# A change to a kernel

A Trainium2 kernel in raw Bass. Each change is traced through the code before it is run; then its result is given, and at the end why.

## The inputs

The reference program's inputs, by name, type and shape:

~~~text
x: float32 [4, 256, 256]
fside_BxS2xS2_0: float32 [4, 256, 256]
ctx_1024: float32 [4, 256, 128]
L0_attn_w_kv_a: float32 [256, 320]
L0_attn_q_a_gamma: float32 [192]
L0_attn_w_qb: float32 [192, 3072]
L0_attn_kv_a_gamma: float32 [64]
L0_attn_w_kvb: float32 [64, 4096]
L0_attn_w_o: float32 [2048, 256]
L0_ffn_router_w: float32 [32, 256]
L0_ffn_e_bias: float32 [32]
L0_ffn_W_gate: float32 [32, 256, 128]
L0_ffn_W_up: float32 [32, 256, 128]
L0_ffn_W_down: float32 [32, 128, 256]
L0_ffn_shared_gate: float32 [256, 256]
L0_ffn_shared_up: float32 [256, 256]
L0_ffn_shared_down: float32 [256, 256]
~~~

## The kernel

This version passes the check below. Parts that the changes do not touch are left out, as marked.

~~~python
from contextlib import ExitStack
import concourse.bass as bass
from concourse import mybir
ALU = mybir.AluOpType
ACT = mybir.ActivationFunctionType
AX = mybir.AxisListType
F32 = mybir.dt.float32
BF16 = mybir.dt.bfloat16
U32 = mybir.dt.uint32
P = 128
B, S, D = 4, 256, 256
NT = B * S // P
NJ = S // P
KD = D // P
NH, DN, DR, DV, QL, KL = 16, 128, 64, 128, 192, 64
DQK = KL + DR
HC = 4
GH = 4
NHU = B * NH
E, TOPK, NG, TKG = 32, 4, 8, 3
EG = E // NG
CAP = 40
SLOTS = E * CAP
NS = SLOTS // P
XG = 4
NG_E = E // XG
XR = 64
I = 128
WE = 2 * KD * I + D
SM_SCALE = 1.0 / float(DN + DR) ** 0.5
EPS_LN, EPS_RMS, EPS_Q, QMAX = 1e-5, 1e-6, 1e-6, 127.0
ROUND = 12582912.0
NOSLOT = 4096.0
BANK_S, BANK_PT, BANK_O, BANK_Q, BANK_W = 0, 2, 3, 4, 5
NBANK = 8
PT_DVE = 0
NW = NBANK - BANK_W
C_ID, C_MASK, C_TRI, C_COS, C_SIN, C_I32, C_I8, C_SLOT0 = 0, 128, 256, 384, 512, 640, 672, 680
NCONST = 712
SLOTS_A, SLOTS_B, SLOTS_C = 9, 10, 5
NHOME = SLOTS_A + SLOTS_B + SLOTS_C
CROSS_AND_ROUTE = (
    ("x_stats", 0), ("x_norm", 2), ("x_T", 4), ("x_smooth", 2), ("x_scale", 1), ("x_back", 4), ("x_qscale", 1),
    ("x_round", 2), ("x_qT", 4), ("x_mm", 3), ("x_tanh", 1), ("x_gate", 1), ("x_smooth2", 2), ("x_scale2", 1),
    ("x_back2", 4), ("x_qscale2", 1), ("x_round2", 2), ("x_qT2", 4), ("x_mm2", 3), ("r_stats", 0), ("r_norm", 2),
    ("r_T", 4), ("r_logit", 3), ("r_groups", 1), ("r_best", 1), ("r_choose", 1), ("r_weights", 1), ("r_pos", 4),
    ("r_slots", 1)) + tuple((f"scatter{i}", 4) for i in range(NJ * TOPK))
def plan():
    places = [[] for _ in range(4 * NHU + 200)]
    steps = [("setup",), ("ln1_stats", 0), ("ln1_norm", 0), ("hT", 0), ("hT", 1), ("fused", 0), ("fused", 1),
             ("prepT", 0), ("latents", 0), ("prepT", 1), ("latents", 1), ("latT", 0), ("prepM", 0),
             ("prepT", 2), ("latT", 1), ("prepT", 3), ("prepT", 4), ("prepM", 1), ("prepT", 5), ("prepT", 6),
             ("prepM", 2), ("prepT", 7), ("ln1_stats", 1), ("ln1_norm", 1), ("prepM", 3)]
    for p, at in ((4, 0), (5, 3), (6, 9), (7, 13)):
        places[at].append(("prepT", 2 * p))
        places[at + 1].append(("prepT", 2 * p + 1))
        places[at + 3].append(("prepM", p))
    for b, at in ((1, 6), (2, 36), (3, 50)):
        if b > 1:
            places[at - 4].append(("ln1_stats", b))
            places[at - 2].append(("ln1_norm", b))
        for t in (2 * b, 2 * b + 1):
            for kind, gap in (("hT", 0), ("fused", 2), ("latents", 5), ("latT", 8)):
                places[at + gap].append((kind, t))
            at += 5
    units = [(NJ * b + j, c) for b in range(B) for c in range(NH // HC) for j in range(NJ)]
    ahead = 3
    for u in units[:ahead]:
        steps += [("q",) + u, ("rope",) + u, ("qT",) + u]
    for b in range(B):
        at = 4 * (NH * (b + 1) + 3) + 2 if b < B - 1 else 4 * NHU
        places[at].append(("y", 2 * b))
        places[at + 2].append(("y_add", 2 * b))
        places[at + 4].append(("y", 2 * b + 1))
        places[at + 5].append(("y_add", 2 * b + 1))
        at += 2
        at += 4
        for kind, gap in CROSS_AND_ROUTE:
            at += gap if b < B - 1 else min(gap, 2)
            places[at].append(("scatter", b, int(kind[-1])) if kind[:-1] == "scatter" else (kind, b))
        places[4 * (NH * b + (15 if b else 2)) + 3].append(("wx", b))
    places[4 * 5 + 1].append(("rwT",))
    for i in range(3):
        places[4 * (6 + i) + 1].append(("shT", i))
    steps += [("attention",)]
    for hn in range(NHU):
        steps.append(("scores", hn))
        steps += places[4 * hn]
        if hn >= 2:
            steps.append(("probsT", hn - 2))
        steps += places[4 * hn + 1]
        u = hn // 2 + ahead
        if u < len(units) and hn % 2 == 0:
            steps.append(("q",) + units[u])
        steps += places[4 * hn + 2]
        if u < len(units) and hn % 2 == 0:
            steps.append(("rope",) + units[u])
        if hn >= 4 and hn % 2 == 0:
            steps.append(("pv", hn // 2 - 2))
        steps += places[4 * hn + 3]
        if u < len(units) and hn % 2 == 1:
            steps.append(("qT",) + units[u])
    steps += [("probsT", NHU - 2), ("pv", NHU // 2 - 2), ("probsT", NHU - 1), ("pv", NHU // 2 - 1), ("tail",)]
    fill = [(f"s{i}", bb) for bb in range(B - 1) for i in range(2)]
    at = 0
    for i, place in enumerate(places[4 * NHU:]):
        steps += place
        at += 1
        if i > 20 and i % 7 == 0 and fill:
            steps.append(fill.pop(0))
    assert not fill
    steps += [("s0", B - 1), ("s1", B - 1)]
    steps += [("xpT", i) for i in range(NS // 2)]
    for g in range(NG_E + 2):
        if g < NG_E:
            steps.append(("gate_up", g))
        if 0 < g <= NG_E:
            steps.append(("hidT", g - 1))
        if g > 1:
            steps.append(("down", g - 2))
    for t in range(NT):
        steps.append(("combine", t))
    return steps
ITEMS = {
    "hT": [("hT", 1)], "fused": [("fused", 1)], "latT": [("latT", 1)],
    "prepT": [("prepT", 1)], "prepM": [("prepM", 1)],
    "q": [("q", 1)], "qT": [("qT", 1)], "y": [("y", 1)],
    "wx": [("fsT", 1), ("cxT", 1)], "rwT": [("rwT", 1)], "shT": [("shT", 1)],
    "x_T": [("xT", 1)], "x_back": [("xs", 1), ("ws", 1)], "x_qT": [("xqT", 1), ("xb", 1)],
    "x_mm": [("h1", 1)], "x_back2": [("as", 1)], "x_qT2": [("aqT", 1), ("wb", 1)], "x_mm2": [("h2", 1)],
    "r_T": [("h3T", 1)], "r_logit": [("logit", 1)], "r_pos": [("pos", 1)],
    "s0": [("sg", 1), ("su", 1)], "s1": [("sd", 1)],
    "xpT": [("xpT", 1)], "gate_up": [("gu", 1)], "hidT": [("hidT", 1)], "down": [("dn", 1)],
}
class Ring:
    def __init__(self, steps):
        self.at = {}
        filled, emptied, n = [0] * NBANK, [0] * NBANK, 0
        ring = list(range(NBANK))
        self.before_attention = None
        for step in steps:
            if step[0] == "attention":
                self.before_attention = list(emptied)
                ring = list(range(BANK_W, NBANK))
            elif step[0] == "tail":
                ring = list(range(NBANK))
            for name, empties in ITEMS.get(step[0], []):
                if name in ("q", "qT"):
                    k = BANK_Q
                else:
                    k = ring[n % len(ring)]
                    n += 1
                self.at[(name,) + step[1:]] = (k, emptied[k], filled[k] + 1, emptied[k] + empties)
                filled[k] += 1
                emptied[k] += empties
def decoder_layer(nc, x, fside, ctx_w, w_kv_a, q_gamma, w_qb, kv_gamma, w_kvb, w_o, router_w, e_bias,
                  w_gate, w_up, w_down, sh_gate, sh_up, sh_down, consts, out):
    steps = plan()
    ring = Ring(steps)
    xp_dram = nc.dram_tensor("expert_rows", (SLOTS, D), F32, kind="Internal").ap()
    y_dram = nc.dram_tensor("expert_out", (E * XR, D), F32, kind="Internal").ap()
    with ExitStack() as stack:
        def sb(name, shape, dt=F32):
            return stack.enter_context(nc.sbuf_tensor(name, shape, dt))
        def sem(name):
            return stack.enter_context(nc.semaphore(name))
        psum = stack.enter_context(nc.psum_tensor("psum", [P, NBANK, 512], F32))
# ... lines 168 to 179 left out
        bias_e = sb("e_bias", [P, E])
        w_mo = sb("w_folded_out", [P, NH // 2, D])
        fs = sb("fside", [P, B, 2, D])
        cx = sb("ctx", [P, B, 2, I])
        rwT = sb("router_wT", [P, KD, E])
        shT = sb("shared_wT", [P, 3, KD, D])
        reg_a = sb("region_a", [P, 6912])
        reg_b = sb("region_b", [P, 8192])
# ... lines 188 to 193 left out
        qT = reg_b[:, 4096:6144].rearrange("p (c h t) -> p c h t", c=2, h=HC)
        wf0 = reg_c[:, 0:2048].rearrange("p (h m) -> p h m", h=NH)
        wf1 = reg_c[0:64, 2048:4096].rearrange("p (h m) -> p h m", h=NH)
        oT = reg_g[:, :].rearrange("p (b i t) -> p b i t", b=2, i=NH // 2)
        xpT = reg_g[:, 0:KD * (SLOTS + XR - CAP)].rearrange("p (k s) -> p k s", k=KD)
# ... lines 199 to 204 left out
        def home(e):
            s = e % NHOME
            if s < SLOTS_A:
                r, o = reg_a, s * WE
            elif s < SLOTS_A + SLOTS_B:
                r, o = reg_b, (s - SLOTS_A) * WE
            else:
                r, o = reg_c, (s - SLOTS_A - SLOTS_B) * WE
            return r[:, o:o + WE]
        def gate_up_of(e):
            return home(e)[:, 0:2 * KD * I].rearrange("p (k m) -> p k m", k=KD)
        def down_of(e):
            return home(e)[:, 2 * KD * I:WE]
# ... lines 218 to 221 left out
        probsT = reg_t[:, 1152:2688].rearrange("p (u q) -> p u q", u=4)
# ... lines 223 to 261 left out
        h3T = sb("h_moeT", [P, B, KD, S])
# ... lines 263 to 291 left out
        sg = {n: sem(n) for n in names}
# ... lines 293 to 296 left out
        def c_(o, n):
            return cst[:, o:o + n]
        ident = c_(C_ID, P)
        def bank(item):
            return psum[:, ring.at[item][0], :]
        def wait_empty(eng, item):
            k, before, _, _ = ring.at[item]
            if before:
                eng.wait_ge(bank_emptied[k], before)
        def wait_filled(eng, item):
            k, _, filled, _ = ring.at[item]
            eng.wait_ge(bank_filled[k], filled)
        def wait_emptied(eng, item):
            k, _, _, after = ring.at[item]
            eng.wait_ge(bank_emptied[k], after)
        def fills(ins, item):
            ins.then_inc(bank_filled[ring.at[item][0]], 1)
        def empties(ins, item):
            ins.then_inc(bank_emptied[ring.at[item][0]], 1)
        step_no = {}
        for step in steps:
# ... lines 318 to 320 left out
        def nth(*step):
            return step_no[step][1]
        q_order = [step for step in steps if step[0] == "qT"]
        @block.sync
        def _(sp):
            def load_expert(e):
                s = ld_experts[e // XG]
                w = gate_up_of(e)
                sp.dma_start(w[:, :, 0:I], w_gate[e].rearrange("(k p) i -> p k i", p=P)).then_inc(s, 16)
                sp.dma_start(w[:, :, I:], w_up[e].rearrange("(k p) i -> p k i", p=P)).then_inc(s, 16)
                sp.dma_start(down_of(e), w_down[e]).then_inc(s, 16)
# ... lines 332 to 369 left out
            for e in range(SLOTS_A + SLOTS_B, NHOME):
                load_expert(e)
            sp.wait_ge(sg["scores_ready"], NHU)
            for e in range(SLOTS_A + 5, SLOTS_A + 8):
                load_expert(e)
            for b in range(B):
                sp.wait_ge(scattered[b], 16 * NJ * TOPK)
            for i in range(NS // 2):
                sp.dma_start(rows[:, 2 * i:2 * i + 2, :],
# ... lines 379 to 381 left out
            def store_outputs(i):
                wait_emptied(sp, ("dn", i))
                sp.dma_start(yv[:, 2 * i:2 * i + 2, :], ybuf[:, i % 3, :].rearrange("p (i d) -> p i d", i=2)
                             ).then_inc(y_stored[i], 16)
            for e in range(NHOME, E):
                if (e - NHOME) % XG == 0:
                    wait_filled(sp, ("dn", (e - NHOME) // XG))
                load_expert(e)
                if (e - NHOME) % XG == XG - 1:
# ... lines 391 to 399 left out
        def _(pe):
            def mm(out_, lhsT, rhs, first=True, last=True):
                return nc.tensor.matmul(out_, lhsT, rhs, start=first, stop=last)
            def mm_halves(out_, lhsT, rhs, first=True, last=True):
                h = P // 2
                mm(out_[0:h], lhsT[:, 0:h], rhs, first, last)
                return mm(out_[h:P], lhsT[:, h:P], rhs, first, last)
            def turn(out_, in_, idn=None):
                return nc.tensor.transpose(out_, in_, ident if idn is None else idn)
            def bf(item):
                return bank(item).bitcast(BF16)
            for step in steps:
# ... lines 412 to 438 left out
                elif kind == "prepT":
                    h, = a
                    if h % (NH // 2) == 0:
                        pe.wait_ge(ld_fold[h // (NH // 2)], 16 * 4)
                    wait_empty(pe, step)
                    turn(bank(step)[:, 0:P], wq0[:, h, :])
# ... lines 445 to 459 left out
                elif kind == "q":
# ... lines 461 to 469 left out
                    fills(mm(bank(step), qn1[:, t, :], wf1[:, HC * c:HC * (c + 1), :], False, True), step)
                elif kind == "qT":
                    u = nth(*step)
                    pe.wait_ge(sg["rope_added"], u + 1)
# ... lines 474 to 481 left out
                elif kind == "scores":
                    hn, = a
                    b, n = hn // NH, hn % NH
                    if n == 0:
                        for j in range(NJ):
                            wait_emptied(pe, ("latT", NJ * b + j))
                    if n % HC == 0:
                        for j in range(NJ):
                            wait_emptied(pe, ("qT", NJ * b + j, n // HC))
                    if hn >= 2:
                        pe.wait_ge(sg["exp_done"], hn - 1)
                    o = psum[:, BANK_S + hn % 2, :]
                    q = qT[:, (hn // HC) % 2, n % HC, :]
                    mm(o[:, 0:P], id_bf[:], mask_bf[:], True, False)
                    mm(o[0:64, 0:64], q[:, 0:64], kT[:, b, 0:64], False, True)
                    mm(o[64:P, 0:P], q[:, 64:P], kT[:, b, 0:P], False, True)
                    mm(o[:, P:3 * P], q[:, P:2 * P], kT[:, b, :], True, False)
                    mm(o[:, 2 * P:3 * P], id_bf[:], mask_bf[:], False, True).then_inc(sg["scores_ready"], 1)
                elif kind == "probsT":
                    hn, = a
                    pe.wait_ge(sg["probs_normed"], hn + 1)
# ... lines 503 to 506 left out
                    last.then_inc(sg["probsT_done"], 1)
                elif kind == "pv":
                    pr, = a
                    b = pr // (NH // 2)
                    pe.wait_ge(sg["probsT_copied"], 2 * pr + 2)
                    if pr % 2 == 0 and pr:
                        pe.wait_ge(sg["heads_copied"], pr // 2)
                    c0 = (pr % 2) * S
                    for i in range(2):
                        mm(ps_o[i * KL:(i + 1) * KL, c0:c0 + S], kv[:, 2 * b, 0:KL],
                           probsT[:, (2 * pr + i) % 4, 0:2 * P], True, False)
                    for i in range(2):
                        last = mm(ps_o[i * KL:(i + 1) * KL, c0 + P:c0 + S], kv[:, 2 * b + 1, 0:KL],
                                  probsT[:, (2 * pr + i) % 4, 2 * P:3 * P], False, True)
                    last.then_inc(sg["heads_done"], 1)
                elif kind == "tail":
                    pe.wait_ge(sg["exp_done"], NHU)
                    pe.wait_ge(sg["probsT_copied"], NHU)
                    pe.wait_ge(sg["heads_copied"], NHU // GH)
                elif kind == "y":
                    t, = a
                    pe.wait_ge(sg["heads_copied"], (NH // GH) * (t // NJ + 1))
                    wait_empty(pe, step)
                    for i in range(NH // 2):
                        last = mm(bank(step)[:, 0:D], oT[:, (t // NJ) % 2, i, (t % 2) * P:(t % 2 + 1) * P], w_mo[:, i, :], i == 0, i == NH // 2 - 1)
                    fills(last, step)
                elif kind == "wx":
                    b, = a
                    item = ("fsT", b)
                    if b == 0:
                        pe.wait_ge(ld["fs"], 16)
                        pe.wait_ge(ld["cx"], 16)
                    wait_empty(pe, item)
                    for k in range(KD):
                        for o in range(2):
                            last = turn(bank(item)[:, k * 256 + o * P:k * 256 + (o + 1) * P],
                                        fs[:, b, o, k * P:(k + 1) * P])
                    fills(last, item)
                    item = ("cxT", b)
                    wait_empty(pe, item)
                    for o in range(2):
                        last = turn(bank(item)[:, o * P:(o + 1) * P], cx[:, b, o, :])
                    fills(last, item)
                elif kind == "rwT":
# ... lines 551 to 554 left out
                    fills(last, step)
                elif kind == "shT":
                    i, = a
                    if i == 0:
# ... lines 559 to 564 left out
                    fills(last, step)
                elif kind == "x_T":
                    b, = a
                    item = ("xT", b)
# ... lines 569 to 574 left out
                    fills(last, item)
                elif kind == "x_back":
                    b, = a
                    for item, src in ((("xs", b), xsT), (("ws", b), wsT)):
                        if item[0] == "xs":
                            wait_emptied(pe, ("xT", b))
                        else:
                            pe.wait_ge(sg["scaledT_w"], b + 1)
                        wait_empty(pe, item)
# ... lines 584 to 626 left out
                elif kind == "x_qT2":
# ... lines 628 to 640 left out
                    fills(last, item)
                elif kind == "x_mm2":
                    b, = a
                    item = ("h2", b)
# ... lines 645 to 647 left out
                    for j in range(NJ):
                        last = mm(bank(item)[:, j * 256:(j + 1) * 256], f[:, j * P:(j + 1) * P], f[:, 256:512])
                    fills(last, item)
                elif kind == "r_T":
                    b, = a
                    item = ("h3T", b)
                    pe.wait_ge(sg["h_ready"], nth("r_stats", b) + 1)
                    wait_empty(pe, item)
# ... lines 656 to 659 left out
                    fills(last, item)
                elif kind == "r_logit":
                    b, = a
                    item = ("logit", b)
                    wait_emptied(pe, ("rwT",))
                    wait_emptied(pe, ("h3T", b))
                    wait_empty(pe, item)
                    for j in range(NJ):
                        for k in range(KD):
                            last = mm_halves(bank(item)[:, j * E:(j + 1) * E], h3T[:, b, k, j * P:(j + 1) * P],
                                      rwT[:, k, :], k == 0, k == KD - 1)
                    fills(last, item)
                elif kind == "r_pos":
                    b, = a
                    item = ("pos", b)
                    pe.wait_ge(sg["chosen_ready"], b + 1)
                    wait_empty(pe, item)
                    for j in range(NJ):
                        t = NJ * b + j
                        last = mm(bank(item)[:, j * E:(j + 1) * E], tri_bf[:], chosen[:, t, :], True, t == 0)
                        for tt in range(t):
                            last = mm(bank(item)[:, j * E:(j + 1) * E], ones_bf[:], chosen[:, tt, :],
                                      False, tt == t - 1)
                    fills(last, item)
                elif kind == "s0":
                    b, = a
                    for i, name in enumerate(("sg", "su")):
                        item = (name, b)
                        wait_emptied(pe, ("shT", i))
                        wait_emptied(pe, ("h3T", b))
                        wait_empty(pe, item)
                        for oh_ in range(2):
                            for k in range(KD):
                                last = mm(bank(item)[:, oh_ * 256:(oh_ + 1) * 256],
                                          shT[:, i, k, oh_ * P:(oh_ + 1) * P], h3T[:, b, k, :], k == 0, k == KD - 1)
                        fills(last, item)
                elif kind == "s1":
                    b, = a
                    item = ("sd", b)
                    wait_emptied(pe, ("shT", 2))
                    wait_emptied(pe, ("su", b))
                    wait_empty(pe, item)
                    for j in range(NJ):
                        for k in range(2):
                            last = mm(bank(item)[:, j * 256:(j + 1) * 256], act_s[:, b % 2, k, j * P:(j + 1) * P],
                                      shT[:, 2, k, :], k == 0, k == 1)
                    fills(last, item)
                elif kind == "xpT":
                    i, = a
                    pe.wait_ge(ld_rows[i], 16)
                    wait_empty(pe, step)
                    for k in range(KD):
                        for s in range(2):
                            last = turn(bank(step)[:, k * 256 + s * P:k * 256 + (s + 1) * P],
                                        rows[:, 2 * i + s, k * P:(k + 1) * P])
                    fills(last, step)
                elif kind == "gate_up":
                    g, = a
                    item = ("gu", g)
                    pe.wait_ge(ld_experts[g], 16 * 3 * XG)
                    for i in range((g * XG * CAP) // 256, min(-(-((g + 1) * XG * CAP + XR - CAP) // 256), NS // 2)):
                        wait_emptied(pe, ("xpT", i))
                    if g == 0:
                        pe.wait_ge(sg["padding_ready"], 1)
                    wait_empty(pe, item)
                    for pair in range(XG // 2):
                        for k in range(KD):
                            for side in range(2):
                                e = g * XG + 2 * pair + side
                                last = mm(bank(item)[side * XR:(side + 1) * XR, pair * 256:(pair + 1) * 256],
                                          xpT[:, k, e * CAP:e * CAP + XR], gate_up_of(e)[:, k, :],
                                          k == 0, k == KD - 1)
                    fills(last, item)
                elif kind == "hidT":
                    g, = a
                    wait_emptied(pe, ("gu", g))
                    wait_empty(pe, step)
                    for pair in range(XG // 2):
                        last = turn(bank(step)[:, pair * P:(pair + 1) * P], hE[:, g % 2, pair * P:(pair + 1) * P])
                    fills(last, step)
                elif kind == "down":
# ... lines 741 to 743 left out
                    wait_empty(pe, item)
                    for pair in range(XG // 2):
                        for side in range(2):
                            e = g * XG + 2 * pair + side
                            c0 = pair * P + side * XR
                            last = mm(bank(item)[side * XR:(side + 1) * XR, pair * 256:(pair + 1) * 256],
                                      hET[:, g % 2, c0:c0 + XR], down_of(e))
                    fills(last, item)
        @block.scalar
        def _(act):
            def copy(out_, in_, scale=1.0):
                return nc.scalar.activation(out_, in_, ACT.Copy, scale=scale)
            for step in steps:
# ... lines 757 to 796 left out
                elif kind == "qT":
# ... lines 798 to 800 left out
                    C = (NH // HC) * b + c
# ... lines 802 to 815 left out
                elif kind == "probsT" and a[0] % 2 != PT_DVE:
                    hn, = a
                    act.wait_ge(sg["probsT_done"], hn + 1)
                    if hn >= 4:
                        act.wait_ge(sg["heads_done"], hn // 2 - 1)
                    copy(probsT[:, hn % 4, :], ps_pt[:, 0:384]).then_inc(sg["probsT_copied"], 1)
                elif kind == "pv" and a[0] % 2 == 1:
                    pr, = a
# ... lines 824 to 828 left out
                    if b == 1 and i0 == 0:
                        act.wait_ge(sg["xp_zeroed"], 16 * (NS // 2))
                    copy(oT[:, b % 2, i0:i0 + 2, :].rearrange("p i t -> p (i t)"), ps_o
                         ).then_inc(sg["heads_copied"], 1)
                elif kind == "wx":
                    b, = a
# ... lines 835 to 857 left out
                elif kind == "x_qscale":
                    b, = a
                    act.wait_ge(sg["inv_ready"], b + 1)
                    if b >= 1:
                        act.wait_ge(sg["q2_ready"], b)
                    for i, item in enumerate((("xs", b), ("ws", b))):
                        for j in range(2):
                            last = copy(qa[:, 2 * i + j, :], bank(item)[:, j * 256:(j + 1) * 256],
                                        sm[:, b, 14 + 2 * i + j:15 + 2 * i + j])
                        empties(last, item)
                elif kind == "x_qT":
                    b, = a
                    wait_filled(act, ("xqT", b))
# ... lines 871 to 877 left out
                elif kind == "x_tanh":
                    b, = a
                    wait_emptied(act, ("h1", b))
                    nc.scalar.activation(gu[:, 2, :], gu[:, 0, :], ACT.Tanh, scale=0.5).then_inc(sg["gate_tanh"], 1)
                elif kind == "x_scale2":
                    b, = a
                    act.wait_ge(sg["smooth_ready2"], b + 1)
# ... lines 885 to 896 left out
                    b, = a
                    wait_filled(act, ("aqT", b))
                    wait_filled(act, ("h1", b))
                    empties(copy(qTs[:].rearrange("p a d -> p (a d)")[:, 0:512],
                                 bank(("aqT", b)).bitcast(BF16)[:, 0:512]), ("aqT", b))
                    wait_filled(act, ("wb", b))
                    empties(copy(sbc[:, 1, :], bank(("wb", b))[:, 0:256]), ("wb", b))
                elif kind == "r_T":
                    b, = a
                    wait_filled(act, ("h3T", b))
                    empties(copy(h3T[:, b].rearrange("p k t -> p (k t)"), bank(("h3T", b))), ("h3T", b))
                elif kind == "r_logit":
                    b, = a
                    wait_filled(act, ("logit", b))
                    if b >= 1:
                        act.wait_ge(sg["weights_ready"], b)
                    empties(nc.scalar.activation(sc[:, 0, :], bank(("logit", b))[:, 0:NJ * E], ACT.Exp, scale=-1.0),
                            ("logit", b))
                elif kind == "s0":
                    b, = a
                    wait_filled(act, ("sg", b))
                    if b >= 1:
                        wait_emptied(act, ("su", b - 1))
                    nc.scalar.activation(es[:, 0, :], bank(("sg", b)), ACT.Tanh, scale=0.5
                                         ).then_inc(sg["shared_tanh"], 1)
                elif kind == "xpT" and a[0] % 2 == 0:
                    i, = a
                    wait_filled(act, step)
                    empties(copy(xpT[:, :, i * 256:(i + 1) * 256],
                                 bank(step).rearrange("p (k s) -> p k s", k=KD)), step)
                elif kind == "gate_up":
                    g, = a
                    wait_filled(act, ("gu", g))
                    if g >= 2:
                        wait_emptied(act, ("gu", g - 2))
                    nc.scalar.activation(
                        th[:, g % 2, :].rearrange("p (i m) -> p i m", i=2),
                        bank(("gu", g)).rearrange("p (i two m) -> p i two m", i=2, two=2)[:, :, 0, :],
                        ACT.Tanh, scale=0.5).then_inc(sg["expert_tanh"], 1)
                elif kind == "hidT":
                    g, = a
# ... lines 938 to 948 left out
        def _(dve):
            v = nc.vector
            chain = [0]
            def link(ins):
                chain[0] += 1
                ins.then_inc(sg["dve_chain"], 1)
                dve.wait_ge(sg["dve_chain"], chain[0])
            def normalise(hn):
                dve.wait_ge(sg["exp_done"], hn + 1)
                link(v.reciprocal(rsum[:, hn, :], sums[:, hn, :]))
                pr = probs[:, hn % 3, :]
                v.tensor_scalar(pr[:, 0:P], pr[:, 0:P], rsum[:, hn, 0:1], None, ALU.mult)
                v.tensor_scalar(pr[:, P:3 * P], pr[:, P:3 * P], rsum[:, hn, 1:2], None, ALU.mult
                                ).then_inc(sg["probs_normed"], 1)
            def ln_stats(tag, b):
                for j in range(NJ):
                    link(v.bn_stats(stats[:, j, :], xres[:, NJ * b + j, :]))
                for j in range(NJ):
                    last = v.bn_aggr(mv[:, tag, NJ * b + j, :], stats[:, j, :])
                last.then_inc(sg["ln_stats"], 1)
            def ln_normalise(tag, b, i, dst):
                dve.wait_ge(sg["ln_rstd"], i + 1)
                for j in range(NJ):
                    t = NJ * b + j
                    last = v.tensor_scalar(dst(j), xres[:, t, :], mv[:, tag, t, 0:1], rstd[:, tag, t:t + 1],
                                           ALU.subtract, ALU.mult)
                last.then_inc(sg["h_ready"], 1)
            for step in steps:
# ... lines 977 to 1055 left out
                elif kind == "probsT":
# ... lines 1057 to 1059 left out
                    if hn % 2 == PT_DVE:
                        dve.wait_ge(sg["probsT_done"], hn + 1)
                        if hn >= 4:
                            dve.wait_ge(sg["heads_done"], hn // 2 - 1)
                        v.tensor_copy(probsT[:, hn % 4, :], ps_pt[:, 0:384]).then_inc(sg["probsT_copied"], 1)
                elif kind == "y_add":
                    t, = a
# ... lines 1067 to 1069 left out
                    if t == NT - 1:
                        v.memset(xpT[:, :, SLOTS:], 0.0).then_inc(sg["padding_ready"], 1)
                elif kind == "wx":
                    b, = a
# ... lines 1074 to 1184 left out
                elif kind == "r_norm":
                    b, = a
                    if b >= 2:
                        dve.wait_ge(scattered[b - 2], 16 * NJ * TOPK)
                        wait_filled(dve, ("h3T", b - 2))
                    ln_normalise(2, b, nth("r_stats", b), lambda j: h3[:, b % 2, j, :])
                elif kind == "r_groups":
# ... lines 1192 to 1235 left out
                elif kind == "r_choose":
# ... lines 1237 to 1243 left out
                    link(last)
                    link(v.tensor_copy(tif[:], topi[:, :, 0:TOPK]))
                    oh4 = oh.rearrange("p (j k e) -> p j k e", j=NJ, k=TOPK)
                    ohp4 = ohp.rearrange("p (j k e) -> p j k e", j=NJ, k=TOPK)
                    link(v.tensor_tensor(
                        oh4, c_(C_I32, E).rearrange("p (a o g) -> p a o g", a=1, o=1).broadcast_to([P, NJ, TOPK, E]),
                        tif[:].rearrange("p j (k o) -> p j k o", o=1).broadcast_to([P, NJ, TOPK, E]), ALU.is_equal))
                    with nc.allow_low_precision("zeros and ones"):
                        v.tensor_reduce(chosen[:, NJ * b:NJ * (b + 1), :], oh4.rearrange("p j k e -> p j e k"), AX.X,
                                        ALU.add).then_inc(sg["chosen_ready"], 1)
                elif kind == "r_weights":
                    b, = a
                    oh4 = oh.rearrange("p (j k e) -> p j k e", j=NJ, k=TOPK)
                    ohp4 = ohp.rearrange("p (j k e) -> p j k e", j=NJ, k=TOPK)
                    link(v.tensor_tensor(
                        ohp4, oh4, sc[:, 1, :].rearrange("p (j o e) -> p j o e", j=NJ, o=1
                                                         ).broadcast_to([P, NJ, TOPK, E]), ALU.mult))
                    wk = slotf[:, 0, :].rearrange("p (j k) -> p j k", j=NJ)
                    link(v.tensor_reduce(wk, ohp4, AX.X, ALU.add))
# ... lines 1263 to 1266 left out
                    link(v.tensor_scalar(ws_, ws_, 2.5, None, ALU.mult))
                    v.tensor_tensor(wk, wk, ws_.rearrange("p (j o) -> p j o", o=1).broadcast_to([P, NJ, TOPK]),
                                    ALU.mult).then_inc(sg["weights_ready"], 1)
                elif kind == "r_slots":
                    b, = a
                    item = ("pos", b)
                    wait_filled(dve, item)
                    pos = bank(item)[:, 0:NJ * E]
                    oh4 = oh.rearrange("p (j k e) -> p j k e", j=NJ, k=TOPK)
                    ohp4 = ohp.rearrange("p (j k e) -> p j k e", j=NJ, k=TOPK)
                    v.tensor_scalar(rt[:, 0, :], pos, float(CAP), NOSLOT, ALU.is_ge, ALU.mult)
                    empties(v.tensor_tensor(
                        rt[:, 1, :].rearrange("p (j e) -> p j e", j=NJ), pos.rearrange("p (j e) -> p j e", j=NJ),
                        c_(C_SLOT0, E).rearrange("p (o e) -> p o e", o=1).broadcast_to([P, NJ, E]), ALU.add), item)
                    wait_emptied(dve, item)
                    link(v.tensor_tensor(rt[:, 2, :], rt[:, 0, :], rt[:, 1, :], ALU.add))
                    link(v.tensor_tensor(
                        ohp4, oh4, rt[:, 2, :].rearrange("p (j o e) -> p j o e", j=NJ, o=1
                                                         ).broadcast_to([P, NJ, TOPK, E]), ALU.mult))
                    sl = slotf[:, 1, :]
                    link(v.tensor_reduce(sl.rearrange("p (j k) -> p j k", j=NJ), ohp4, AX.X, ALU.add))
                    tt = slice(NJ * b, NJ * (b + 1))
                    v.tensor_copy(scat[:, tt, :].rearrange("p j k -> p (j k)"), sl)
                    link(v.tensor_scalar(slotf[:, 3, :], sl, float(SLOTS - 1), None, ALU.min))
                    v.scalar_tensor_tensor(gath[:, tt, :].rearrange("p j k -> p (j k)"),
                                           tif[:].rearrange("p j k -> p (j k)"), float(XR - CAP), slotf[:, 3, :],
                                           ALU.mult, ALU.add)
                    link(v.tensor_scalar(slotf[:, 2, :], sl, float(SLOTS), None, ALU.is_lt))
                    dve.wait_ge(sg["weights_ready"], b + 1)
                    v.tensor_tensor(wtok[:, tt, :].rearrange("p j k -> p (j k)"), slotf[:, 0, :], slotf[:, 2, :],
                                    ALU.mult).then_inc(sg["slots_ready"], 1)
                elif kind == "s0":
                    b, = a
                    dve.wait_ge(sg["shared_tanh"], b + 1)
                    empties(v.scalar_tensor_tensor(es[:, 1, :], es[:, 0, :], 1.0, bank(("sg", b)),
                                                   ALU.add, ALU.mult), ("sg", b))
                    wait_emptied(dve, ("sg", b))
                    wait_filled(dve, ("su", b))
                    if b >= 2:
                        wait_filled(dve, ("sd", b - 2))
                    empties(v.scalar_tensor_tensor(act_s[:, b % 2].rearrange("p k t -> p (k t)"), es[:, 1, :], 0.5,
                                                   bank(("su", b)), ALU.mult, ALU.mult), ("su", b))
                elif kind == "s1":
                    b, = a
                    item = ("sd", b)
                    wait_filled(dve, item)
                    xb = xres[:, NJ * b:NJ * (b + 1), :].rearrange("p j d -> p (j d)")
                    empties(v.tensor_tensor(xb, bank(item), xb, ALU.add), item)
                elif kind == "xpT" and a[0] % 2 == 1:
                    i, = a
                    wait_filled(dve, step)
                    empties(v.tensor_copy(xpT[:, :, i * 256:(i + 1) * 256],
                                          bank(step).rearrange("p (k s) -> p k s", k=KD)), step)
                elif kind == "gate_up":
                    g, = a
                    item = ("gu", g)
                    dve.wait_ge(sg["expert_tanh"], g + 1)
                    gu4 = bank(item).rearrange("p (i two m) -> p i two m", i=2, two=2)
                    tg = th[:, g % 2, :].rearrange("p (i m) -> p i m", i=2)
                    gg = th[:, 2 + g % 2, :].rearrange("p (i m) -> p i m", i=2)
                    link(v.scalar_tensor_tensor(gg, tg, 1.0, gu4[:, :, 0, :], ALU.add, ALU.mult))
# ... lines 1328 to 1331 left out
                elif kind == "combine":
                    t, = a
                    if t == 0:
                        for b in range(B):
                            wait_emptied(dve, ("sd", b))
                    for k in range(TOPK):
                        n = (t % 2) * TOPK + k
                        dve.wait_ge(gathered[n], 16 * (t // 2 + 1))
                        ins = v.scalar_tensor_tensor(xres[:, t, :], gbuf[:, n, :], wtok[:, t, k:k + 1],
                                                     xres[:, t, :], ALU.mult, ALU.add)
                        if k < TOPK - 1:
                            link(ins)
                    ins.then_inc(sg["combined"], 1)
        @block.gpsimd
        def _(pool):
            g = nc.gpsimd
            chain = [0]
            def link(ins):
                chain[0] += 1
                ins.then_inc(sg["pool_chain"], 1)
                pool.wait_ge(sg["pool_chain"], chain[0])
            for step in steps:
# ... lines 1354 to 1388 left out
                elif kind == "scatter":
                    b, i = a
                    if i == 0:
                        pool.wait_ge(sg["slots_ready"], b + 1)
                        if b == 0:
                            pool.wait_ge(sg["xp_zeroed"], 16 * (NS // 2))
                    j, k = i // TOPK, i % TOPK
                    g.indirect_dma_start(
# ... lines 1397 to 1399 left out
                elif kind == "combine":
# ... lines 1401 to 1406 left out
                    for k in range(TOPK):
                        n = (t % 2) * TOPK + k
                        g.indirect_dma_start(
                            out=gbuf[:, n, :], out_offset=None, in_=y_dram,
                            in_offset=bass.IndirectOffsetOnAxis(ap=gath[:, t, k:k + 1], axis=0),
                            bounds_check=E * XR - 1, oob_is_err=False).then_inc(gathered[n], 16)
def shape_constants():
    import numpy as np
# ... lines 1415 to 1430 left out
_INS = ['x', 'fside_BxS2xS2_0', 'ctx_1024', 'L0_attn_w_kv_a', 'L0_attn_q_a_gamma', 'L0_attn_w_qb',
        'L0_attn_kv_a_gamma', 'L0_attn_w_kvb', 'L0_attn_w_o', 'L0_ffn_router_w', 'L0_ffn_e_bias', 'L0_ffn_W_gate',
        'L0_ffn_W_up', 'L0_ffn_W_down', 'L0_ffn_shared_gate', 'L0_ffn_shared_up', 'L0_ffn_shared_down']
def kernel(**inputs):
# ... lines 1435 to 1442 left out
    for name, a in given.items():
        arrays[f"in_{name}_dram"] = a
        args.append(nc.dram_tensor(f"in_{name}_dram", a.shape, _mybir.dt.from_np(a.dtype), kind="ExternalInput").ap())
    args.append(nc.dram_tensor("out_0_dram", (B, S, D), F32, kind="ExternalOutput").ap())
# ... lines 1447 to 1450 left out
~~~

## The check

Each version is built for the chip and then run in the instruction-level simulator with its race detector on. The run must end, and the outputs must be finite and agree with the reference within bounds. A version can fail by a data race, a semaphore race, a deadlock, NaN or inf, wrong values, a read of memory that it has not written, or a refusal by the build. The simulator fills memory that was never written with NaN and refuses most reads of bytes that still belong to an earlier tile. The race detector takes semaphore waits and drains, with what follows from them, as order. Queue order serves between TensorE's matmuls and transposes, except in the row-tile case below; on another engine it does not order a compute instruction's write after an earlier compute instruction's read, whatever the distance. It also counts as data races, when nothing orders them, two engines on one PSUM bank and 32-partition quadrant, reads included; two matmuls from different row tiles of one tiling mode into one bank and quadrant; and two Pool instructions in which different Q7 cores both read or both write the same 16 partitions, the cores being counted from each operand's start partition. A wait on an engine's compute instruction covers its earlier compute instructions. Most reads of SBUF or PSUM bytes last written under another tensor's name are refused, padding included.

## Change 1, to the kernel above

~~~diff
--- before.py
+++ after.py
@@ -67,18 +67,25 @@
     ahead = 3
     for u in units[:ahead]:
         steps += [("q",) + u, ("rope",) + u, ("qT",) + u]
+    def late(kind, b):
+        return ("scatter", b, int(kind[7:])) if kind.startswith("scatter") else (kind, b)
     for b in range(B):
-        at = 4 * (NH * (b + 1) + 3) + 2 if b < B - 1 else 4 * NHU
-        places[at].append(("y", 2 * b))
+        places[4 * (NH * b + (15 if b else 2)) + 3].append(("wx", b))
+        if b == B - 1:
+            break
+        at = 4 * (NH * (b + 1) + 3) + 2
+        places[at].append(("y_first", 2 * b))
+        places[at].append(("y_last", 2 * b))
         places[at + 2].append(("y_add", 2 * b))
-        places[at + 4].append(("y", 2 * b + 1))
+        places[at + 4].append(("y_first", 2 * b + 1))
+        places[at + 4].append(("y_last", 2 * b + 1))
         places[at + 5].append(("y_add", 2 * b + 1))
-        at += 2
-        at += 4
+        at += 6
         for kind, gap in CROSS_AND_ROUTE:
-            at += gap if b < B - 1 else min(gap, 2)
-            places[at].append(("scatter", b, int(kind[-1])) if kind[:-1] == "scatter" else (kind, b))
-        places[4 * (NH * b + (15 if b else 2)) + 3].append(("wx", b))
+            at += gap if b < B - 2 else min(gap, 3)
+            if b == B - 2 and kind.startswith("scatter"):
+                break
+            places[at].append(late(kind, b))
     places[4 * 5 + 1].append(("rwT",))
     for i in range(3):
         places[4 * (6 + i) + 1].append(("shT", i))
@@ -100,18 +107,30 @@
         steps += places[4 * hn + 3]
         if u < len(units) and hn % 2 == 1:
             steps.append(("qT",) + units[u])
-    steps += [("probsT", NHU - 2), ("pv", NHU // 2 - 2), ("probsT", NHU - 1), ("pv", NHU // 2 - 1), ("tail",)]
-    fill = [(f"s{i}", bb) for bb in range(B - 1) for i in range(2)]
-    at = 0
-    for i, place in enumerate(places[4 * NHU:]):
-        steps += place
-        at += 1
-        if i > 20 and i % 7 == 0 and fill:
-            steps.append(fill.pop(0))
-    assert not fill
-    steps += [("s0", B - 1), ("s1", B - 1)]
-    steps += [("xpT", i) for i in range(NS // 2)]
+    b = B - 1
+    steps += [("probsT", NHU - 2), ("pv", NHU // 2 - 2), ("y_first", 2 * b), ("probsT", NHU - 1),
+              ("y_first", 2 * b + 1), ("pv", NHU // 2 - 1), ("tail",), ("y_last", 2 * b), ("y_last", 2 * b + 1),
+              ("y_add", 2 * b), ("y_add", 2 * b + 1)]
+    fill = {
+        "x_T": [("s_gate", 0), ("s_up", 0)], "x_smooth": [("s_silu", 0)], "x_scale": [("s_mul", 0)],
+        "x_back": [("s_down", 0), ("s_gate", 1)], "x_round": [("s_silu", 1)],
+        "x_mm": [("s_up", 1), ("s_gate", 2)], "x_smooth2": [("s_add", 0)], "x_scale2": [("s_mul", 1)],
+        "x_back2": [("s_down", 1)], "x_round2": [("s_silu", 2)],
+        "x_mm2": [("s_up", 2)], "r_norm": [("s_mul", 2)], "r_logit": [("s_down", 2), ("s_gate", 3)],
+        "r_weights": [("s_add", 1)], "r_pos": [("s_up", 3)],
+        "r_slots": [("s_add", 2), ("s_silu", 3), ("s_mul", 3), ("s_down", 3), ("s_add", 3)]}
+    scatters = [("scatter", b - 1, i) for i in range(NJ * TOPK)]
+    for kind, _ in CROSS_AND_ROUTE:
+        steps.append(late(kind, b))
+        if kind in ("x_norm", "x_smooth", "x_scale", "x_qscale", "x_round", "x_qT", "x_smooth2", "x_scale2"):
+            steps.append(scatters.pop(0))
+        steps += fill.get(kind, [])
+    assert not scatters
+    turned = 0
     for g in range(NG_E + 2):
+        while turned < min(-(-((g + 1) * XG * CAP + XR - CAP) // (2 * P)), NS // 2):
+            steps.append(("xpT", turned))
+            turned += 1
         if g < NG_E:
             steps.append(("gate_up", g))
         if 0 < g <= NG_E:
@@ -124,12 +143,12 @@
 ITEMS = {
     "hT": [("hT", 1)], "fused": [("fused", 1)], "latT": [("latT", 1)],
     "prepT": [("prepT", 1)], "prepM": [("prepM", 1)],
-    "q": [("q", 1)], "qT": [("qT", 1)], "y": [("y", 1)],
+    "q": [("q", 1)], "qT": [("qT", 1)], "y_first": [("y", 1)],
     "wx": [("fsT", 1), ("cxT", 1)], "rwT": [("rwT", 1)], "shT": [("shT", 1)],
     "x_T": [("xT", 1)], "x_back": [("xs", 1), ("ws", 1)], "x_qT": [("xqT", 1), ("xb", 1)],
     "x_mm": [("h1", 1)], "x_back2": [("as", 1)], "x_qT2": [("aqT", 1), ("wb", 1)], "x_mm2": [("h2", 1)],
     "r_T": [("h3T", 1)], "r_logit": [("logit", 1)], "r_pos": [("pos", 1)],
-    "s0": [("sg", 1), ("su", 1)], "s1": [("sd", 1)],
+    "s_gate": [("sg", 1)], "s_up": [("su", 1)], "s_down": [("sd", 1)],
     "xpT": [("xpT", 1)], "gate_up": [("gu", 1)], "hidT": [("hidT", 1)], "down": [("dn", 1)],
 }
 class Ring:
@@ -523,13 +542,19 @@
                     pe.wait_ge(sg["exp_done"], NHU)
                     pe.wait_ge(sg["probsT_copied"], NHU)
                     pe.wait_ge(sg["heads_copied"], NHU // GH)
-                elif kind == "y":
+                elif kind in ("y_first", "y_last"):
                     t, = a
-                    pe.wait_ge(sg["heads_copied"], (NH // GH) * (t // NJ + 1))
-                    wait_empty(pe, step)
-                    for i in range(NH // 2):
-                        last = mm(bank(step)[:, 0:D], oT[:, (t // NJ) % 2, i, (t % 2) * P:(t % 2 + 1) * P], w_mo[:, i, :], i == 0, i == NH // 2 - 1)
-                    fills(last, step)
+                    item = ("y", t)
+                    n = NH // 2 - 2
+                    quads = (NH // GH) * (t // NJ) + (NH // GH - 1 if kind == "y_first" else NH // GH)
+                    pe.wait_ge(sg["heads_copied"], quads)
+                    if kind == "y_first":
+                        wait_empty(pe, item)
+                    for i in range(n) if kind == "y_first" else range(n, NH // 2):
+                        last = mm(bank(item)[:, 0:D], oT[:, (t // NJ) % 2, i, (t % 2) * P:(t % 2 + 1) * P],
+                                  w_mo[:, i, :], i == 0, i == NH // 2 - 1)
+                    if kind == "y_last":
+                        fills(last, item)
                 elif kind == "wx":
                     b, = a
                     item = ("fsT", b)
@@ -681,19 +706,19 @@
                             last = mm(bank(item)[:, j * E:(j + 1) * E], ones_bf[:], chosen[:, tt, :],
                                       False, tt == t - 1)
                     fills(last, item)
-                elif kind == "s0":
-                    b, = a
-                    for i, name in enumerate(("sg", "su")):
-                        item = (name, b)
-                        wait_emptied(pe, ("shT", i))
-                        wait_emptied(pe, ("h3T", b))
-                        wait_empty(pe, item)
-                        for oh_ in range(2):
-                            for k in range(KD):
-                                last = mm(bank(item)[:, oh_ * 256:(oh_ + 1) * 256],
-                                          shT[:, i, k, oh_ * P:(oh_ + 1) * P], h3T[:, b, k, :], k == 0, k == KD - 1)
-                        fills(last, item)
-                elif kind == "s1":
+                elif kind in ("s_gate", "s_up"):
+                    b, = a
+                    i = ("s_gate", "s_up").index(kind)
+                    item = (("sg", "su")[i], b)
+                    wait_emptied(pe, ("shT", i))
+                    wait_emptied(pe, ("h3T", b))
+                    wait_empty(pe, item)
+                    for oh_ in range(2):
+                        for k in range(KD):
+                            last = mm(bank(item)[:, oh_ * 256:(oh_ + 1) * 256],
+                                      shT[:, i, k, oh_ * P:(oh_ + 1) * P], h3T[:, b, k, :], k == 0, k == KD - 1)
+                    fills(last, item)
+                elif kind == "s_down":
                     b, = a
                     item = ("sd", b)
                     wait_emptied(pe, ("shT", 2))
@@ -912,7 +937,7 @@
                         act.wait_ge(sg["weights_ready"], b)
                     empties(nc.scalar.activation(sc[:, 0, :], bank(("logit", b))[:, 0:NJ * E], ACT.Exp, scale=-1.0),
                             ("logit", b))
-                elif kind == "s0":
+                elif kind == "s_gate":
                     b, = a
                     wait_filled(act, ("sg", b))
                     if b >= 1:
@@ -1295,18 +1320,20 @@
                     dve.wait_ge(sg["weights_ready"], b + 1)
                     v.tensor_tensor(wtok[:, tt, :].rearrange("p j k -> p (j k)"), slotf[:, 0, :], slotf[:, 2, :],
                                     ALU.mult).then_inc(sg["slots_ready"], 1)
-                elif kind == "s0":
+                elif kind == "s_silu":
                     b, = a
                     dve.wait_ge(sg["shared_tanh"], b + 1)
                     empties(v.scalar_tensor_tensor(es[:, 1, :], es[:, 0, :], 1.0, bank(("sg", b)),
                                                    ALU.add, ALU.mult), ("sg", b))
+                elif kind == "s_mul":
+                    b, = a
                     wait_emptied(dve, ("sg", b))
                     wait_filled(dve, ("su", b))
                     if b >= 2:
                         wait_filled(dve, ("sd", b - 2))
                     empties(v.scalar_tensor_tensor(act_s[:, b % 2].rearrange("p k t -> p (k t)"), es[:, 1, :], 0.5,
                                                    bank(("su", b)), ALU.mult, ALU.mult), ("su", b))
-                elif kind == "s1":
+                elif kind == "s_add":
                     b, = a
                     item = ("sd", b)
                     wait_filled(dve, item)
~~~

### Trace

1. The diff, hunk by hunk.
 - `plan()` first part: adds `late`; for b=0..2, `y` becomes `y_first`/`y_last`; b=3 leaves the places table; gaps become `min(gap, 3)` for b=2, whose scatters are skipped.
 - `plan()` tail: the walk over `places[4 * NHU:]` is removed; b=3 steps, shared-expert pieces and b=2 scatters are listed explicitly; `xpT` moves into the expert loop.
 - `ITEMS`: bank items are keyed by `y_first`, `s_gate`, `s_up`, `s_down`.
 - PE: `y` is split at pair 6; `s0`/`s1` become `s_gate`/`s_up`/`s_down`.
 - ACT: `s0` becomes `s_gate`.
 - DVE: `s0`/`s1` become `s_silu`, `s_mul`, `s_add`.

2. Split of `y`. For t=6, `y_first` waits `heads_copied` for 4*3+3 = 15, `y_last` for 16. Quad 15 is written at pv 29. `y_first` 6 is issued after pv 30, which itself waits for 15, so the wait can be met. The first part reads i=0..5, the three quads copied by then; the second reads i=6,7. Start is set at i=0 only, stop at i=7.

3. Can something clear the written bits of that bank in between? Between `y_first` 6 and `y_last` 6 the PE runs probsT 63, `y_first` 7 and pv 31. `y_first` 7 takes the next of the ring's banks 5..7, and PT and O are banks 2 and 3. The Trainium skill's PSUM page states that a first matmul clears bits only in its own bank and quadrants, so the partial sum survives. For b<3 the two halves are adjacent steps. `bank(item)` uses ("y", t), and ITEMS registers that name once per `y_first`. This closes.

4. Order of the shared-expert pieces. `s_gate` 1 comes at x_back; ACT waits for ("su", 0) emptied, done by `s_mul` 0 at x_scale. `s_silu` 1 at x_round rewrites es[:, 1, :], which `s_mul` 0 read; its `shared_tanh` wait for 2 follows ACT's wait on that read's completion, so the order carries. `s_gate` 2 at x_mm waits for `s_mul` 1 at x_scale2, a step later in the list. ACT's queue therefore stops at x_mm. Does DVE need ACT to reach `s_mul` 1?

5. Following that: ACT's `s_gate` 2 waits for ("su", 1) emptied. That comes from DVE's `s_mul` 1, listed after x_tanh, x_gate, x_smooth2 and x_scale2. ACT's x_tanh 3 increments `gate_tanh` and stands after `s_gate` 2 in ACT's program. The fill list places `s_gate` 2 under "x_mm", before x_tanh. The printed lines do not show DVE's x_gate, but a wait on `gate_tanh` there would close a cycle: ACT in `s_gate` 2, DVE in x_gate. The deciding DVE line lies in the omitted 1074 to 1184, so this stays a strong suspicion: no other reader of `gate_tanh` is printed.

6. Which places are still emitted? The attention loop walks hn=0..63 and places[4*hn] to places[4*hn+3], so indices 0..255. The old code then walked places[256:]; the new code has no such loop. Anything put at 256 or higher is lost unless listed in the tail.

7. Batch 0: at = 4*(16+3)+2 = 78, then 84. Full gaps up to r_slots sum to 60 (with x_T, x_back, x_qT, x_back2, x_qT2, r_T and r_pos each one more than the 53 of step 8), giving 144; six scatters of gap 4 end at 168. Batch 1: 142+6 = 148, r_slots at 208, scatters to 232. Both fit below 256.

8. Batch 2: at = 4*(48+3)+2 = 206, then 212 for x_stats. With gaps capped at 3:
 - x_norm 214, x_T 217, x_smooth 219, x_scale 220, x_back 223, x_qscale 224, x_round 226, x_qT 229, x_mm 232;
 - x_tanh 233, x_gate 234, x_smooth2 236, x_scale2 237, x_back2 240, x_qscale2 241, x_round2 243, x_qT2 246, x_mm2 249;
 - r_stats 249, r_norm 251, r_T 254, r_logit 257, r_groups 258, r_best 259, r_choose 260, r_weights 261, r_pos 264, r_slots 265.
 
 The table has 4*64+200 = 456 entries, so no index fails. Seven steps, r_logit 2 to r_slots 2, sit at 257 and up and are never emitted.

9. Does the tail list emit them? It calls `late(kind, b)` with b = B - 1 = 3, and of batch 2's cross-and-route steps only `("scatter", b - 1, i)`. `assert not scatters` checks only those six scatters. So routing of batch 2 is absent from every engine's program.

10. Semaphore totals over the run. `chosen_ready` is incremented in r_choose for b=0, 1, 3: three in all. PE's r_pos 3 runs `pe.wait_ge(sg["chosen_ready"], b + 1)`, for 4. `weights_ready` gets 2 before r_weights 3; ACT's r_logit 3 waits `act.wait_ge(sg["weights_ready"], b)`, for 3. Its Exp is what gives batch 3 its scores. `slots_ready` holds 2 when Pool meets scatter (2, 0), which waits for 3; only r_slots 3 could supply it, and r_slots 3 itself waits `weights_ready` for 4 where at most 3 exist.

11. Could these be met otherwise? The printed increments are attached only to those steps, one per batch. The PE wait for 4 with at most three increments cannot be met on any schedule. Pool stops at scatter (2, 0), listed after x_norm 3; SP waits `scattered[2]` for 96 before it loads the rows, and no expert work follows.

12. Might the build stop first on a missing `ring.at` key such as ("logit", 2)? The printed users of "logit" and "pos" take their own b only. Printed s_gate, s_down and r_T of batch 2 use ("h3T", 2), and r_T 2 at 254 is emitted. An omitted line naming ("pos", b - 1) would raise, but none is shown.

13. `xpT` pacing: g=0 needs ceil(184/256) = 1 block, g=1 needs ceil(344/256) = 2, and g=7 has the cap of 5. These match the bound in `gate_up`, so every awaited item has an earlier fill. Order here is sound.

14. Weighing. The y split and the xpT pacing hold. The lost routing steps of batch 2 leave waits that nothing can satisfy, certain on every schedule; the `s_gate` 2 cycle before x_tanh, if the unseen wait stands, hangs even earlier with the same class. The forecast is a run that stops with ACT, PE, DVE, Pool and SP waiting for ever.

Verdict before the run: it deadlocks (chance of passing: 3 in 100).

### Result

The version deadlocked.

~~~text
DeadlockException: Deadlock detected!
simulate(): machine quiescent with 7 timeline(s) still parked — deadlock:
  Core 0: DVE waits for PL, PL waits for DVE.
  Core 0: DVE is stuck at I-4876 (TensorScalarPtr, kernel.py:1127): smooth_root (Sem165) is 3 and must be >= 4. PL I-5397 (TensorTensor, kernel.py:1409) would add 1, but comes 2 instructions after I-5394, where PL is stuck.
  Core 0: PL is stuck at I-5394 (RegisterMove, just before kernel.py:1423): slots_ready (Sem180) is 2 and must be >= 3. DVE I-5039 (TensorTensor, kernel.py:1321) would add 1, but comes 94 instructions after I-4876, where DVE is stuck.
  Core 0: ACT is stuck at I-3370 (EventSemaphore, just before kernel.py:780): smooth_ready (Sem166) is 3 and must be >= 4. DVE I-4878 (Reciprocal, kernel.py:1128) would add 1, but comes 1 instruction after I-4876, where DVE is stuck.
  Core 0: SP is stuck at I-169 (EventSemaphore, just before kernel.py:397): scattered2 (Sem191) is 0 and must be >= 128. PL I-5395 (DMACopy, kernel.py:1423) would add 16, but comes 1 instruction after I-5394, where PL is stuck; 7 more instructions would add to it.
  Core 0: PE is stuck at I-2149 (EventSemaphore, just before kernel.py:427): bank_emptied1 (Sem137) is 3 and must be >= 4. ACT I-3372 (Activation, kernel.py:780) would add 1, but comes 2 instructions after I-3370, where ACT is stuck; 6 more instructions would add to it.
~~~

## Trying a fix

Steps 8 to 10 found it: `slots_ready` stays at 2, below 3, because `r_slots` 2 at 265 is lost. Capping gaps at 2 puts it at 255, the last emitted place. Step 5's likely cycle is mended too: `s_gate` 2 moves behind `s_mul` 1.

~~~diff
--- before.py
+++ after.py
@@ -83,5 +83,5 @@
         at += 6
         for kind, gap in CROSS_AND_ROUTE:
-            at += gap if b < B - 2 else min(gap, 3)
+            at += gap if b < B - 2 else min(gap, 2)
             if b == B - 2 and kind.startswith("scatter"):
                 break
@@ -115,5 +115,5 @@
         "x_T": [("s_gate", 0), ("s_up", 0)], "x_smooth": [("s_silu", 0)], "x_scale": [("s_mul", 0)],
         "x_back": [("s_down", 0), ("s_gate", 1)], "x_round": [("s_silu", 1)],
-        "x_mm": [("s_up", 1), ("s_gate", 2)], "x_smooth2": [("s_add", 0)], "x_scale2": [("s_mul", 1)],
+        "x_mm": [("s_up", 1)], "x_smooth2": [("s_add", 0)], "x_scale2": [("s_mul", 1), ("s_gate", 2)],
         "x_back2": [("s_down", 1)], "x_round2": [("s_silu", 2)],
         "x_mm2": [("s_up", 2)], "r_norm": [("s_mul", 2)], "r_logit": [("s_down", 2), ("s_gate", 3)],
~~~

Capped gaps sum to 43, so batch 2 runs from 212 to 255 and all its routing is emitted. Moving `s_gate` 2 crosses no step that takes a bank: the ring order h1, su, sg, as stays, and `s_silu` 2 still follows. The margin is zero places but sufficient. The remaining risk is a race in the left-out lines, or a wait there that the first deadlock hid, in the batch 3 tail or the expert loop. Chance of passing: 83 in 100.

The patched version passed the check.

The run confirms that the patched version ends and passes; it was not run on a chip. The cap of 2 cures the fault by emitting the seven lost steps of batch 2. It gives up the change's wider spacing for that batch. Listing those steps ahead of the first batch 2 scatter would emit them too. Moving `s_gate` 2 gives up its early place under `x_mm`; it rests on a guess at left-out DVE lines, and no run tested it alone.

## Why change 1 failed

A wait needs enough increments that can be reached; the rule comes from the code. Before the change, the loop over `places[4 * NHU:]` emitted whatever the attention loop left, so no gap could lose a step. The Trainium skill's hang page lists unsatisfiable semaphore waits as a cause of hangs, so a chip would hang too (not run).

The trace in hindsight. Steps 8 to 10 decided it, with the right cause. False steps:
- Step 1, "b=3 leaves the places table": its `y` and cross-and-route steps do, but `("wx", 3)` stays in it, at 255.
- Step 7, "six scatters of gap 4 end at 168": NJ * TOPK is 8, so they end at 176, and batch 1's at 240, not 232.
- Step 9, "only those six scatters": eight. Its "routing of batch 2 is absent" is too wide: `r_stats`, `r_norm` and `r_T` of batch 2, at 249 to 254, are emitted.
- Step 11, "waits `scattered[2]` for 96": 128, as the message shows.
- Step 12, "s_gate, s_down and r_T of batch 2 use ("h3T", 2)": the printed `s_down` waits for `("shT", 2)` and `("su", b)` and does not use `h3T`; `s_gate` and `s_up` do.
- Step 14, "hangs even earlier": `s_gate` 2 follows `x_mm`, after the first batch 2 scatter, where Pool already stops.

Step 5 rested on left-out DVE lines, so its cycle is likely but was never run. The patched version no longer has it, because `s_gate` 2 now follows `s_mul` 1. The first result settles step 12's doubt: the build went through.

To carry over. When a schedule table loses the loop that emitted its tail, recompute the last index placed for every batch and confirm each step beyond the remaining loop is emitted elsewhere, then compare each wait with the increments that can be reached before it.
